# Moving the steady-state stores of value rows to DRAM from the Sync queue to the Pool queue, with semaphores of their own

A Trainium2 kernel in raw Bass, reviewed for correctness before it was run.

## The reference

~~~python
import numpy as np
import jax
import jax.numpy as jnp
def _softmax(x, axis=-1):
    return jax.nn.softmax(x, axis=axis)
def _gelu(x):
    return jax.nn.gelu(x, approximate=True)
def _silu(x):
    return jax.nn.silu(x)
def _sigmoid(x):
    return jax.nn.sigmoid(x)
def _layernorm(x, axis=-1, eps=1e-05):
    m = jnp.mean(x, axis=axis, keepdims=True)
    v = jnp.var(x, axis=axis, keepdims=True)
    return (x - m) / jnp.sqrt(v + eps)
def _scatter_add(tgt, idx, src, axis=0):
    return tgt.at[idx].add(src)
def _segment_sum(src, seg, n):
    return jax.ops.segment_sum(src, seg, n)
kernel_name = 'mk_conv_preact_d1_conv_nhwc512_r2_c3d0ce'
def setup_inputs(seed: int=0):
    np.random.seed(seed)
    _w = jnp.asarray
    def _rec_inputs():
        import jax
        import jax.numpy as jnp
        _gk = jax.random.key(seed)
        x = -0.0003957 + 1 * jax.random.normal(jax.random.fold_in(_gk, 1), (8, 56, 56, 256), jnp.float32)
        return x
    x = _rec_inputs()
    def _L0_conv_setup():
        import jax, jax.numpy as jnp
        import numpy as np
        DIM = 256
        HEADS = 8
        HEAD_DIM = DIM // HEADS
        N_WIN = 7
        TOPK = 4
        SCALE = DIM ** (-0.5)
        def _grid2seq(t, rs):
            B, C, H, W = t.shape
            rh, rw = (H // rs[0], W // rs[1])
            t = t.reshape(B, HEADS, HEAD_DIM, rh, rs[0], rw, rs[1])
            t = t.transpose(0, 1, 3, 5, 4, 6, 2)
            return (t.reshape(B, HEADS, rh * rw, rs[0] * rs[1], HEAD_DIM), rh, rw)
        def _seq2grid(t, rh, rw, rs):
            B, m, nreg, _, d = t.shape
            t = t.reshape(B, m, rh, rw, rs[0], rs[1], d)
            t = t.transpose(0, 1, 6, 2, 4, 3, 5)
            return t.reshape(B, m * d, rh * rs[0], rw * rs[1])
        key = jax.random.key(seed)
        ks = jax.random.split(key, 7)
        B, H, W = (8, 56, 56)
        x = jax.random.normal(ks[0], (B, H, W, DIM), dtype=jnp.float32)
        qkv_w = jax.random.normal(ks[1], (3 * DIM, DIM), dtype=jnp.float32) * DIM ** (-0.5)
        qkv_b = jnp.zeros((3 * DIM,), dtype=jnp.float32)
        lepe_w = jax.random.normal(ks[2], (DIM, 1, 3, 3), dtype=jnp.float32) * 0.1
        lepe_b = jnp.zeros((DIM,), dtype=jnp.float32)
        out_w = jax.random.normal(ks[3], (DIM, DIM), dtype=jnp.float32) * DIM ** (-0.5)
        out_b = jnp.zeros((DIM,), dtype=jnp.float32)
        return {'x': x, 'qkv_w': qkv_w, 'qkv_b': qkv_b, 'lepe_w': lepe_w, 'lepe_b': lepe_b, 'out_w': out_w, 'out_b': out_b}
    _L0_conv_all = _L0_conv_setup()
    _L0_conv_in = {k: v for k, v in _L0_conv_all.items() if k in ('qkv_w', 'qkv_b', 'lepe_w', 'lepe_b', 'out_w', 'out_b')}
    del _L0_conv_all
    return {'x': x, 'L0_conv_qkv_w': _L0_conv_in['qkv_w'], 'L0_conv_qkv_b': _L0_conv_in['qkv_b'], 'L0_conv_lepe_w': _L0_conv_in['lepe_w'], 'L0_conv_lepe_b': _L0_conv_in['lepe_b'], 'L0_conv_out_w': _L0_conv_in['out_w'], 'L0_conv_out_b': _L0_conv_in['out_b']}
def reference(x, L0_conv_qkv_w, L0_conv_qkv_b, L0_conv_lepe_w, L0_conv_lepe_b, L0_conv_out_w, L0_conv_out_b):
    import jax
    import jax.numpy as jnp
    def _L0_conv_ref(x, qkv_w, qkv_b, lepe_w, lepe_b, out_w, out_b):
        import jax, jax.numpy as jnp
        import numpy as np
        DIM = 256
        HEADS = 8
        HEAD_DIM = DIM // HEADS
        N_WIN = 7
        TOPK = 4
        SCALE = DIM ** (-0.5)
        def _grid2seq(t, rs):
            B, C, H, W = t.shape
            rh, rw = (H // rs[0], W // rs[1])
            t = t.reshape(B, HEADS, HEAD_DIM, rh, rs[0], rw, rs[1])
            t = t.transpose(0, 1, 3, 5, 4, 6, 2)
            return (t.reshape(B, HEADS, rh * rw, rs[0] * rs[1], HEAD_DIM), rh, rw)
        def _seq2grid(t, rh, rw, rs):
            B, m, nreg, _, d = t.shape
            t = t.reshape(B, m, rh, rw, rs[0], rs[1], d)
            t = t.transpose(0, 1, 6, 2, 4, 3, 5)
            return t.reshape(B, m * d, rh * rs[0], rw * rs[1])
        xc = x.transpose(0, 3, 1, 2)
        N, C, H, W = xc.shape
        rs = (H // N_WIN, W // N_WIN)
        qkv = jnp.einsum('nchw,oc->nohw', xc, qkv_w) + qkv_b[None, :, None, None]
        q, k, v = jnp.split(qkv, 3, axis=1)
        def pool(t):
            t = t.reshape(N, C, N_WIN, rs[0], N_WIN, rs[1])
            return t.mean(axis=(3, 5))
        q_r = jax.lax.stop_gradient(pool(q)).transpose(0, 2, 3, 1).reshape(N, N_WIN * N_WIN, C)
        k_r = jax.lax.stop_gradient(pool(k)).reshape(N, C, N_WIN * N_WIN)
        a_r = q_r @ k_r
        _, idx_r = jax.lax.top_k(a_r, TOPK)
        idx_r = jnp.broadcast_to(idx_r[:, None], (N, HEADS, N_WIN * N_WIN, TOPK))
        qs, rh, rw = _grid2seq(q, rs)
        ks_, _, _ = _grid2seq(k, rs)
        vs, _, _ = _grid2seq(v, rs)
        bsz, nh, kv_nreg, kv_rsz, hd = ks_.shape
        q_nreg = qs.shape[2]
        idx = idx_r[:, :, :, :, None, None]
        key_g = jnp.take_along_axis(ks_[:, :, None], idx, axis=3)
        val_g = jnp.take_along_axis(vs[:, :, None], idx, axis=3)
        key_g = key_g.reshape(bsz, nh, q_nreg, TOPK * kv_rsz, hd)
        val_g = val_g.reshape(bsz, nh, q_nreg, TOPK * kv_rsz, hd)
        attn = jnp.einsum('bhnqd,bhnkd->bhnqk', qs * SCALE, key_g)
        attn = jax.nn.softmax(attn, axis=-1)
        out = jnp.einsum('bhnqk,bhnkd->bhnqd', attn, val_g)
        out = _seq2grid(out, rh, rw, rs)
        lepe = jax.lax.conv_general_dilated(v, lepe_w, window_strides=(1, 1), padding='SAME', feature_group_count=DIM, dimension_numbers=('NCHW', 'OIHW', 'NCHW'))
        lepe = lepe + lepe_b[None, :, None, None]
        out = out + lepe
        out = jnp.einsum('nchw,oc->nohw', out, out_w) + out_b[None, :, None, None]
        return out.transpose(0, 2, 3, 1)
    def _gn(v, G=32, eps=1e-05):
        B_, H_, W_, C_ = v.shape
        g = v.reshape(B_, H_, W_, G, C_ // G)
        m = jnp.mean(g, axis=(1, 2, 4), keepdims=True)
        s = jnp.var(g, axis=(1, 2, 4), keepdims=True)
        return ((g - m) / jnp.sqrt(s + eps)).reshape(v.shape)
    def _ln_c(v, eps=1e-06):
        m = jnp.mean(v, axis=-1, keepdims=True)
        s = jnp.var(v, axis=-1, keepdims=True)
        return (v - m) / jnp.sqrt(s + eps)
    def _ln_t(v, eps=1e-05):
        m = jnp.mean(v, axis=-1, keepdims=True)
        s = jnp.var(v, axis=-1, keepdims=True)
        return (v - m) / jnp.sqrt(s + eps)
    def _to_tokens(v):
        B_, H_, W_, C_ = v.shape
        return v.reshape(B_, H_ * W_, C_)
    def _from_tokens(t, like):
        return t.reshape(like.shape)
    x = x + _L0_conv_ref(_gn(x), L0_conv_qkv_w, L0_conv_qkv_b, L0_conv_lepe_w, L0_conv_lepe_b, L0_conv_out_w, L0_conv_out_b)
    return x
_drawn_inputs = setup_inputs
def setup_inputs(seed=0):
    import zlib
    import numpy as np
    out = dict(_drawn_inputs(seed))
    spreads = {'L0_conv_qkv_b': (0.0, 0.1), 'L0_conv_lepe_b': (0.0, 0.1), 'L0_conv_out_b': (0.0, 0.1)}
    factors = {}
    for name, (base, spread) in spreads.items():
        noise = np.random.default_rng([zlib.crc32(name.encode()), seed]).standard_normal(out[name].shape)
        drawn = base * np.exp(spread * noise) if base else spread * noise
        out[name] = jnp.asarray(drawn.astype(out[name].dtype))
    for name, factor in factors.items():
        out[name] = (out[name] * factor).astype(out[name].dtype)
    return out
~~~

## The kernel before

This version passed the check below.

Parts that the change does not touch are left out, as marked.

~~~python
from contextlib import ExitStack
import concourse.bass as bass
from concourse import mybir
F32 = mybir.dt.float32
U32 = mybir.dt.uint32
ALU = mybir.AluOpType
ACT = mybir.ActivationFunctionType
AX = mybir.AxisListType
P = 128
NB, H, W, C = 8, 56, 56, 256
HEADS, HD = 8, 32
NWIN, TOPK = 7, 4
RS = H // NWIN
RT = RS * RS
NREG = NWIN * NWIN
ROW = RS * W
TOK = H * W
KC = C // P
HG = P // HD
KEYS = TOPK * RT
CH = KEYS // P
PADW = W + 2
TWO = PADW + W
GROUP = C // 32
EPS = 1e-5
SCALE = C ** -0.5
TAPS = 9
MID_TAP = 4
OUTER_TAPS = [t for t in range(TAPS) if t != MID_TAP]
LAST = NWIN - 1
GROUPS = {0: NWIN}
LAST_TAP = KC * (TAPS - 1) - KC
V_SLOTS = 4
K_SLOTS = 2
Q_RING = 2
X_RING = 2 * NWIN
LEPE_RING = 4
BANDS = NWIN + 1
EARLY_BANKS = 6
ALL = NB * NREG
ROWS = NB * NWIN
KV_LEAD = NWIN
Q_LEAD = 2
TAP_LEAD = 1
MID_LEAD = 2
NORM_LEAD = NWIN + 1
STAT_LEAD = 2 * NWIN
LOAD_LEAD = 2 * NWIN + 1
STEPS = ROWS + 1
TAIL = ROWS - NWIN
LATE_GROUPS = ((5, 12, 19), (26, 33, 40), (6, 13, 20), (27, 34, 41), (8, 15, 22), (29, 36, 43), (10, 17),
               (24, 31, 38), (45, 47))
LATE = [g for group in LATE_GROUPS for g in group]
LATE_AT = {TAIL: (0,), TAIL + 1: (1,), TAIL + 2: (2,), TAIL + 3: (3,), TAIL + 4: (4,), TAIL + 5: (5, 6),
           TAIL + 6: (7, 8)}
LATE_SETS = 3
LATE_SLOTS = 3
QUARTERS = 2 * KC
DUO = 2
HALF = ROW // 2
# ... lines 61 to 72 left out
DUOS = list(duos())
DUO_OF = {first + i: h for h, (first, n) in enumerate(DUOS) for i in range(n)}
BODIES = [(h, [first + i - 1 for i in range(n) if first + i]) for h, (first, n) in enumerate(DUOS)]
# ... lines 76 to 90 left out
def step_kind(s):
    if s >= TAIL:
        return "tail"
    if s % NWIN == 0:
        return "first"
    if s % NWIN == LAST:
        return "last"
    return "short" if s - 1 in LATE else "full"
def late_rows(s):
    return [g for i in LATE_AT.get(s, ()) for g in LATE_GROUPS[i]]
def early_order():
    for n in range(NWIN):
        yield from (("v", n, 0), ("v", n, 1))
        if n:
            yield from (("vt", n - 1, 0), ("vt", n - 1, 1))
        if n == 4:
            yield "rm", 0, 0
    yield from (("vt", LAST, 0), ("vt", LAST, 1), ("q", 0, 0), ("q", 0, 1))
    for n in range(NWIN):
        yield from (("k", n, 0), ("k", n, 1))
def step_order(s):
    n, qn = s + KV_LEAD, s + Q_LEAD
    v0, v1, k0, k1, vt0, vt1 = ((kind, n, m) for kind in ("v", "k", "vt") for m in range(2))
    o0, o1, q0, q1 = ("out", s - 1, 0), ("out", s - 1, 1), ("q", qn, 0), ("q", qn, 1)
    kind = step_kind(s)
# ... lines 116 to 125 left out
def pieces(key):
    if key[0] == "vt":
        return 1, 3
    if key[0] == "rm":
        return 2 * KC, 1
    return QUARTERS, 2
def quotas(h, slots):
    if not is_duo(h) or not slots:
        return [0] * (2 * len(slots))
    return [4, 5, 4, 0] if len(slots) == DUO else [4, 0]
def fill_plan():
    order = [(s, [key for key in step_order(s) if is_row(key[1])]) for s in range(STEPS)]
# ... lines 138 to 140 left out
    for h, slots in BODIES:
        places = []
        quota = quotas(h, slots)
        for f, enough in enumerate(quota):
            slot = slots[f // 2]
            if f == len(quota) - 1 or not enough:
                done = slot + 1 if f % 2 else slot + 0.5
                goal = sum(load[:int(done // NWIN)]) + (load[int(done // NWIN)] * (done % NWIN) / NWIN
                                                        if done < STEPS * NWIN else 0)
            else:
                goal = spent + enough
            place = []
            while at < len(stream):
# ... lines 154 to 157 left out
                if place and place[-1][0] == key:
                    place[-1] = (key, place[-1][1], i + 1)
                else:
                    place.append((key, i, i + 1))
                spent += weight
# ... lines 163 to 168 left out
PLAN = fill_plan()
def ended(h, f):
    if not 0 <= h < len(PLAN) or f >= len(PLAN[h]):
        return []
    return [key for key, _, last in PLAN[h][f] if last == pieces(key)[0]]
# ... lines 174 to 187 left out
def attention_kernel(nc, x, w_qkv, w_out, b_qkv, b_out, w_tap, b_tap, ident_d, group_d, v_dram, spill, out):
    place, early_chunks = chunk_places()
    with ExitStack() as ctx:
        def sb(name, shape, dt=F32):
            return ctx.enter_context(nc.sbuf_tensor(name, shape, dt))
        def sem(name):
            return ctx.enter_context(nc.semaphore(name))
# ... lines 195 to 206 left out
        lepe = sb("lepe", [P, KC, LEPE_RING, ROW])
        v_band = sb("v_band", [P, BANDS, KC, RS + 2, PADW])
        v_stage = sb("v_stage", [TWO, 2, 4, C])
        resid = sb("resid", [P, 2, KC, ROW])
        probs = sb("probs", [P, HG, KEYS])
# ... lines 212 to 222 left out
        var2 = sb("var2", [P, KC])
        rstd = sb("rstd", [P, KC])
        neg_half = sb("neg_half", [P, KC])
        shift = sb("shift", [P, KC])
        shift_sum = sb("shift_sum", [P, KC])
        x_sum = sb("x_sum", [P, KC, NREG])
        xn_sum = sb("xn_sum", [P, KC, NREG])
        qk_mean = sb("qk_mean", [P, 2 * KC, NREG])
        affinity = qk_mean[0:NREG, 0, :]
        top = sb("top", [NREG, 8])
        top_idx = sb("top_idx", [NREG, 8], U32)
        idx_row = sb("idx_row", [1, TOPK * NREG], U32)
        s_bank = ctx.enter_context(nc.psum_tensor("s_bank", [P, HG, 512], F32))
        pt_bank = ctx.enter_context(nc.psum_tensor("pt_bank", [P, 512], F32))
        o_bank = ctx.enter_context(nc.psum_tensor("o_bank", [P, 512], F32))
        chunk_bank = [ctx.enter_context(nc.psum_tensor(f"chunk_bank{i}", [P, 512], F32)) for i in range(2)]
        early_bank = [chunk_bank[0][:, :], chunk_bank[1][:, :], s_bank[:, 0, :], s_bank[:, 1, :], s_bank[:, 2, :],
                      pt_bank[:, :]]
        ident_in, weights_in, idx_in = map(sem, ("ident_in", "weights_in", "idx_in"))
        x_loaded = [sem(f"x_loaded{i}") for i in range(X_RING)]
        v_stored = [sem(f"v_stored{i}") for i in range(2)]
        v_sel_in = [sem(f"v_sel_in{i}") for i in range(V_SLOTS)]
        resid_in = [sem(f"resid_in{i}") for i in range(2)]
        out_stored = [sem(f"out_stored{i}") for i in range(2)]
        spilled = sem("spilled")
        late_in = [sem(f"late_in{i}") for i in range(LATE_SETS * LATE_SLOTS)]
        late_x_in = [sem(f"late_x_in{i}") for i in range(LATE_SETS * LATE_SLOTS)]
        late_stored = [sem(f"late_stored{i}") for i in range(LATE_SETS)]
        chunk_full = [sem(f"chunk_full{i}") for i in range(EARLY_BANKS)]
        chunk_free = [sem(f"chunk_free{i}") for i in range(EARLY_BANKS)]
        dve_self = sem("dve_self")
        setup_done, zeros_done, edges_clear = sem("setup_done"), sem("zeros_done"), sem("edges_clear")
        x_read, early_normed, row_normed = sem("x_read"), sem("early_normed"), sem("row_normed")
        mean_full, var_full, aff_full, aff_taken, mean_taken, var_eps = map(
            sem, ("mean_full", "var_full", "aff_full", "aff_taken", "mean_taken", "var_eps"))
        mean_done, var_done, rstd_ready, scale_ready = map(
            sem, ("mean_done", "var_done", "rstd_ready", "scale_ready"))
        sums_ready, means_evac, top_done = map(sem, ("sums_ready", "means_evac", "top_done"))
        halo_done, mid_done, lepe_step, lepe_rows = map(sem, ("halo_done", "mid_done", "lepe_step", "lepe_rows"))
        k_sel_done = sem("k_sel_done")
        scores_done, max_done, exp_done, inv_done, o_normed = map(
            sem, ("scores_done", "max_done", "exp_done", "inv_done", "o_normed"))
        recips_done, recips_turned, recips_evac = map(sem, ("recips_done", "recips_turned", "recips_evac"))
        probs_turned, probs_t_evac, attn_done, o_row_done = map(
            sem, ("probs_turned", "probs_t_evac", "attn_done", "o_row_done"))
        def side(at, n):
            return o_bank[:, at:at + n]
        def image_work(h):
            for slot in BODIES[h][1]:
                s, rc = divmod(slot, NWIN)
                if s % NWIN == LAST and is_row(s + STAT_LEAD) and rc in (1, 3):
                    return True
                if step_kind(s) == "first" and rc == 5:
                    return True
            return False
        def turn_bank(h, j):
            return o_bank if j == 2 and not image_work(h) else pt_bank
        late_x = k_all[:, 0, :, :].rearrange("p k t -> p (k t)").rearrange("p (i r) -> p i r", r=ROW)
        def late_set(i):
# ... lines 282 to 289 left out
        def bank_of(kind, n, k):
            return early_bank[place[kind, n, k][0]]
        def wait_bank(eng, kind, n, k):
            i, before = place[kind, n, k]
            if before:
                eng.wait_ge(chunk_free[i], before)
        def wait_full(eng, kind, n, k):
            i, before = place[kind, n, k]
            eng.wait_ge(chunk_full[i], before + 1)
        def wait_taken(eng, kind, n, k):
            i, before = place[kind, n, k]
            eng.wait_ge(chunk_free[i], before + 1)
        def full(kind, n, k):
            return chunk_full[place[kind, n, k][0]]
        def free(kind, n, k):
            return chunk_free[place[kind, n, k][0]]
        def x_reads(n):
            return KC * (n + 1) if n < NWIN else KC * NWIN + 2 * KC * (n - NWIN + 1)
        def wait_x(eng, n):
            eng.wait_ge(x_loaded[n % X_RING], 16 * (n // X_RING + 1))
        def by_region(flat):
            return flat.rearrange("p (g r c) -> p r g c", g=NWIN, r=RS)
        def by_image(flat):
            return flat.rearrange("p (r g c) -> p r g c", r=RS, g=NWIN)
        def in_image(flat):
            return flat.rearrange("p (r c) -> p r c", c=W)
        N_WEIGHTS = 7
        def chosen(engine, r, n):
            first = TOPK * (r % NREG)
            words = nc.values_load_multi_w_load_instructions(
                idx_row[0:1, first:first + n * TOPK], engines=[engine], min_val=0, max_val=NREG - 1,
                skip_runtime_bounds_check_because="max_index gives one of the 49 regions")[1]
            return {r + i: words[TOPK * i:TOPK * (i + 1)] for i in range(n)}
        block = ctx.enter_context(nc.Block())
        @block.sync
        def _(sp):
            def store_values(n):
                b, rr = divmod(n, NWIN)
                for m in range(2):
                    wait_taken(sp, "vt", n, m)
                if b >= 2 and rr == 0:
                    sp.wait_ge(attn_done, NREG * (b - 1))
                for h in range(2):
                    sp.dma_start(v_dram[b % 2, h:RS:2, rr * W:(rr + 1) * W, :].rearrange("q t d -> t q d"),
                                 v_stage[PADW * h:PADW * h + W, n % 2, :, :]).then_inc(v_stored[n % 2], 16)
            value_regions = {}
            def select_values(r):
                b = r // NREG
                if r % NREG == 0:
                    sp.wait_ge(idx_in, 16 * (b + 1))
                if r % NWIN in GROUPS:
                    value_regions.update(chosen(mybir.EngineType.SP, r, GROUPS[r % NWIN]))
                reg = value_regions.pop(r)
                if r % NREG == 0:
                    n = b * NWIN + LAST
                    sp.wait_ge(v_stored[0], 32 * (n // 2 + 1))
                    sp.wait_ge(v_stored[1], 32 * ((n + 1) // 2))
                if r >= V_SLOTS:
                    sp.wait_ge(attn_done, r - V_SLOTS + 1)
                kept = v_dram[(r // NREG) % 2]
                for j in range(TOPK):
                    half = RT * (j % 2)
                    sp.dma_start(v_sel[half:half + RT, r % V_SLOTS, j // 2, :],
                                 kept[:, bass.ds(reg[j] * RS, RS), :]).then_inc(v_sel_in[r % V_SLOTS], 16)
            def load_index(b):
                sp.wait_ge(top_done, b + 1)
                if b:
                    sp.wait_ge(k_sel_done, NREG * b - NWIN + 1)
                sp.dma_start(idx_row[:], top_idx[:, 0:TOPK]).then_inc(idx_in, 16)
            sp.dma_start(ident[:], ident_d).then_inc(ident_in, 16)
            sp.dma_start(group[:], group_d).then_inc(weights_in, 16)
            sp.dma_start(bqkv[:], b_qkv).then_inc(weights_in, 16)
            sp.dma_start(taps[:], w_tap).then_inc(weights_in, 16)
            sp.dma_start(btap[:], b_tap).then_inc(weights_in, 16)
            sp.dma_start(wqkv[:], w_qkv.rearrange("(k p) o -> p k o", p=P)).then_inc(weights_in, 16)
            sp.dma_start(wout[:], w_out.rearrange("(k p) o -> p k o", p=P)).then_inc(weights_in, 16)
            sp.dma_start(bout[:], b_out).then_inc(weights_in, 16)
            for n in range(NWIN):
                store_values(n)
                if n == 3:
                    load_index(0)
            select_values(0)
            select_values(1)
            for s in range(STEPS):
                rr, kv = s % NWIN, s + KV_LEAD
                for rc in range(NWIN):
                    r = s * NWIN + rc
                    if rc == 4 and rr == LAST and is_row(kv):
                        store_values(kv)
                    if is_region(r + 2):
                        select_values(r + 2)
                    if rc == 0 and rr == 1 and is_row(kv - 1):
                        store_values(kv - 1)
                    if rc == 1 and rr == LAST and is_row(kv):
                        load_index(kv // NWIN)
                    if rc == 6 and rr not in (0, LAST) and is_row(kv):
                        store_values(kv)
            for i in range(2):
                sp.wait_ge(out_stored[i], 16 * (ROWS // 2))
            for i in range(LATE_SETS):
                sp.wait_ge(late_stored[i], 16 * (len(LATE_GROUPS) // LATE_SETS))
        @block.gpsimd
        def _(pool):
            key_regions = {}
            def gather_keys(r):
                b = r // NREG
                if r % NREG == 0:
                    pool.wait_ge(idx_in, 16 * (b + 1))
                if r % NWIN in GROUPS:
                    key_regions.update(chosen(mybir.EngineType.Pool, r, GROUPS[r % NWIN]))
                if r % NREG == 0:
                    wait_taken(pool, "k", b * NWIN + LAST, 0)
                    wait_taken(pool, "k", b * NWIN + LAST, 1)
                reg = key_regions.pop(r)
                if r >= K_SLOTS:
                    pool.wait_ge(scores_done, r - K_SLOTS + 1)
                for j in range(TOPK):
                    last = pool.tensor_copy(k_sel[:, r % K_SLOTS, :, RT * j:RT * (j + 1)],
                                            k_all[:, b % 2, :, bass.ds(reg[j] * RT, RT)])
                last.then_inc(k_sel_done, 1)
            def take_region(r):
                g, rc = divmod(r, NWIN)
                h = DUO_OF[r]
                pool.wait_ge(o_normed, h + 1)
                if rc == 0:
                    pool.wait_ge(lepe_rows, g + 1)
                cols = slice(RS * rc, RS * (rc + 1))
                cells = lepe[:, :, g % LEPE_RING, :].rearrange("p k (r c) -> p k r c", c=W)[:, :, :, cols]
                pool.tensor_tensor(cells, o_norm[:, r - DUOS[h][0], :].rearrange("p (k r c) -> p k r c", k=KC, r=RS),
                                   cells, ALU.add).then_inc(o_row_done, 1)
            def mid_tap(n, k):
                wait_taken(pool, "v", n, k)
                if n >= LEPE_RING and k == 0:
                    if n - LEPE_RING in LATE:
                        wait_full(pool, "out", n - LEPE_RING, 0)
                        pool.wait_ge(spilled, 16 * (sorted(LATE).index(n - LEPE_RING) + 1))
                    else:
                        wait_full(pool, "out", n - LEPE_RING, 1)
                pool.tensor_scalar(in_image(lepe[:, k, n % LEPE_RING, :]),
                                   v_band[:, n % BANDS, k, 1:1 + RS, 1:1 + W], taps[:, k, MID_TAP:MID_TAP + 1],
                                   btap[:, k:k + 1], ALU.mult, ALU.add).then_inc(mid_done, 1)
            def halo(n):
                rr = n % NWIN
                wait_taken(pool, "v", n, 0)
                wait_taken(pool, "v", n, 1)
                if n >= BANDS - 1:
                    pool.wait_ge(lepe_rows, n - BANDS + 2)
                here, above, below = n % BANDS, (n - 1) % BANDS, (n + 1) % BANDS
                if rr:
                    last = pool.tensor_copy(v_band[:, above, :, RS + 1, 1:1 + W], v_band[:, here, :, 1, 1:1 + W])
                else:
                    last = pool.memset(v_band[:, above, :, RS + 1, 1:1 + W], 0.0)
                if rr < LAST:
                    last = pool.tensor_copy(v_band[:, below, :, 0, 1:1 + W], v_band[:, here, :, RS, 1:1 + W])
                else:
                    last = pool.memset(v_band[:, below, :, 0, 1:1 + W], 0.0)
                    if n == ROWS - 1:
                        last = pool.memset(v_band[:, here, :, RS + 1, 1:1 + W], 0.0)
                last.then_inc(halo_done, 1)
            def load_x(n):
                if n >= X_RING:
                    for kind in ("k", "q"):
                        for k in range(KC):
                            wait_full(pool, kind, n - X_RING, k)
                pool.dma_start(xn[:, :, n % X_RING, :], x[n]).then_inc(x_loaded[n % X_RING], 16)
            def image_rstd(b):
                pool.wait_ge(var_eps, b + 1)
                pool.tensor_tensor(rstd[:], var2[:], neg_half[:], ALU.pow).then_inc(rstd_ready, 1)
            def normalize(n, k):
                pool.wait_ge(scale_ready, n // NWIN + 1)
                pool.wait_ge(x_read, x_reads(n))
                row = xn[:, k, n % X_RING, :]
                pool.tensor_scalar(row, row, rstd[:, k:k + 1], shift[:, k:k + 1], ALU.mult, ALU.add
                                   ).then_inc(row_normed, 1)
            def load_resid(g):
                if g >= 2:
                    pool.wait_ge(out_stored[g % 2], 16 * (g // 2))
                if g in LATE:
                    pool.dma_start(resid[:, g % 2, 0, :], x[g, :, 0, :]).then_inc(resid_in[g % 2], 16)
                else:
                    pool.dma_start(resid[:, g % 2, :, :], x[g]).then_inc(resid_in[g % 2], 16)
            def store_row(g):
                wait_taken(pool, "out", g, 0)
                if g in LATE:
                    pool.dma_start(out[g, :, 0, :], resid[:, g % 2, 0, :]).then_inc(out_stored[g % 2], 16)
                else:
                    wait_taken(pool, "out", g, 1)
                    pool.dma_start(out[g], resid[:, g % 2, :, :]).then_inc(out_stored[g % 2], 16)
            def spill_row(g):
                pool.wait_ge(o_row_done, NWIN * (g + 1))
                pool.dma_start(spill[LATE.index(g)], lepe[:, :, g % LEPE_RING, :]).then_inc(spilled, 16)
            def load_late(g):
                i, slot = late_place(g)
                if i < LATE_SETS:
                    wait_full(pool, "q", ROWS - X_RING + slot, 0)
                    wait_full(pool, "q", ROWS - X_RING + slot, 1)
                else:
                    for before in LATE_GROUPS[i - LATE_SETS]:
                        wait_full(pool, "late", before, 1)
                pool.wait_ge(spilled, 16 * (sorted(LATE).index(g) + 1))
                pool.dma_start(xn[:, :, slot, :], spill[LATE.index(g)]).then_inc(late_in[slot], 16)
            def load_late_x(g):
                i, slot = late_place(g)
                if i < LATE_SETS:
                    pool.wait_ge(k_sel_done, NREG * (NB - 1))
                else:
                    pool.wait_ge(late_stored[i % LATE_SETS], 16 * (i // LATE_SETS))
                pool.dma_start(late_x[:, slot, :], x[g, :, 1, :]).then_inc(late_x_in[slot], 16)
# ... lines 498 to 503 left out
            pool.memset(neg_half[:], -0.5).then_inc(zeros_done, 1)
            pool.memset(v_band[:, :, :, :, 0:PADW:PADW - 1].rearrange("p b k r c -> p (b k r) c"), 0.0)
            pool.memset(v_band[:, 0, :, 0, 1:1 + W], 0.0).then_inc(edges_clear, 1)
            pool.wait_ge(zeros_done, 1)
# ... lines 508 to 518 left out
            for h, slots in BODIES:
                for r in regions_of(h + 1):
                    gather_keys(r)
                for i, slot in enumerate(slots):
                    s, rc = divmod(slot, NWIN)
                    rr, kv, xr = s % NWIN, s + KV_LEAD, s + STAT_LEAD
                    if i == min(1, len(slots) - 1):
                        for r in regions_of(h - 1):
                            take_region(r)
                    if rc == 0 and is_row(s + LOAD_LEAD):
                        load_x(s + LOAD_LEAD)
                    elif rc == 1 and is_row(s + MID_LEAD):
                        mid_tap(s + MID_LEAD, 0)
                    elif rc == 2:
                        if is_row(s + MID_LEAD):
                            mid_tap(s + MID_LEAD, 1)
                        if s - 1 in LATE:
                            spill_row(s - 1)
                    elif rc == 3:
                        if rr and is_row(kv):
                            halo(kv)
                        if rr == LAST and is_row(xr):
                            image_rstd(xr // NWIN)
                    elif rc == 4 and is_row(s + NORM_LEAD):
                        normalize(s + NORM_LEAD, 1)
                    elif rc == 5:
                        if is_row(s + NORM_LEAD):
                            normalize(s + NORM_LEAD, 0)
                        if is_row(s):
                            load_resid(s)
                    elif rc == 6:
                        if is_row(s - 1):
                            store_row(s - 1)
                        if rr == 0 and is_row(kv):
                            halo(kv)
                    if rc == 1:
                        for i in LATE_AT.get(s - 1, ())[1:]:
                            store_late(i)
                    elif rc == 3:
                        for i in LATE_AT.get(s, ())[:1]:
                            store_late(i)
                    if rc >= 3 and late_rows(s + 1)[rc - 3:rc - 2] and rc < 6:
                        load_late(late_rows(s + 1)[rc - 3])
                    elif rc < 2:
                        for g in (late_rows(TAIL + 5) if s == TAIL + 4 else late_rows(s) if s == TAIL + 6 else [])[
                                rc + 3:rc + 4]:
                            load_late(g)
                            load_late_x(g)
                    if rc >= 4 and late_rows(s + 1)[rc - 4:rc - 3]:
                        load_late_x(late_rows(s + 1)[rc - 4])
        @block.scalar
        def _(act):
            def k_out(n, k):
                if not is_row(n):
                    return
                b, rr = divmod(n, NWIN)
                if b >= 2 and rr == 0:
                    act.wait_ge(k_sel_done, NREG * (b - 1))
                wait_full(act, "k", n, k)
                act.activation(by_region(k_all[:, b % 2, k, rr * ROW:(rr + 1) * ROW]),
                               by_image(bank_of("k", n, k)[:, 0:ROW]), ACT.Identity,
                               bias=bqkv[:, KC + k:KC + k + 1]).then_inc(free("k", n, k), 1)
            def v_out(n, k):
                if not is_row(n):
                    return
                if n >= BANDS and k == 0:
                    act.wait_ge(lepe_rows, n - BANDS + 1)
                wait_full(act, "v", n, k)
                act.activation(v_band[:, n % BANDS, k, 1:1 + RS, 1:1 + W], in_image(bank_of("v", n, k)[:, 0:ROW]),
                               ACT.Identity, bias=bqkv[:, 2 * KC + k:2 * KC + k + 1]).then_inc(free("v", n, k), 1)
            def vt_out(n, m):
                if not is_row(n):
                    return
                if n >= 2:
                    act.wait_ge(v_stored[n % 2], 32 * (n // 2))
                wait_full(act, "vt", n, m)
                bank = bank_of("vt", n, m)
                act.copy(v_stage[:, n % 2, 2 * m:2 * m + 2, :].rearrange("p q c -> p (q c)"), bank[0:TWO, :]
                         ).then_inc(free("vt", n, m), 1)
            def q_out(n, k):
                if not is_row(n):
                    return
                if n >= Q_RING:
                    act.wait_ge(scores_done, NWIN * (n - Q_RING + 1))
                wait_full(act, "q", n, k)
                act.activation(q_all[:, n % Q_RING, k, :, :].rearrange("p g (r c) -> p r g c", r=RS),
                               by_image(bank_of("q", n, k)[:, 0:ROW]), ACT.Identity,
                               bias=bq_scaled[:, k:k + 1], scale=SCALE).then_inc(free("q", n, k), 1)
            def qk_means_out(b):
                wait_full(act, "rm", b * NWIN, 0)
                if b:
                    act.wait_ge(top_done, b)
                for m in range(2 * KC):
                    ins = act.activation(qk_mean[:, m, :], bank_of("rm", b * NWIN, 0)[:, NREG * m:NREG * (m + 1)],
                                         ACT.Identity, bias=bqkv[:, m:m + 1], scale=1.0 / RT)
                ins.then_inc(free("rm", b * NWIN, 0), 1)
            def exp(h, j):
                if not is_duo(h):
                    return
                t = turns_before(h) + j
                act.wait_ge(max_done, t + 1)
                if t >= 2:
                    act.wait_ge(probs_turned, t - 1)
                if j == 0 and h >= 2:
                    act.wait_ge(inv_done, h - 1)
                for i, (u, at) in enumerate(heads_of(h, j)):
                    col = 2 * j + i
                    act.activation(probs[:, 2 * (j % 2) + i, :], s_bank[:, u, KEYS * at:KEYS * (at + 1)], ACT.Exp,
                                   bias=neg_max[:, h % 2, col:col + 1],
                                   accum_out=denom[:, h % 2, col:col + 1]).then_inc(exp_done, 1)
            def probs_t_out(h, j):
                if not is_duo(h):
                    return
                act.wait_ge(probs_turned, turns_before(h) + j + 1)
                if j == 0 and h:
                    act.wait_ge(attn_done, DUOS[h][0])
                act.copy(probs_t[:, j, :], turn_bank(h, j)[:, :]).then_inc(probs_t_evac, 1)
            act.wait_ge(weights_in, 16 * N_WEIGHTS)
            act.wait_ge(setup_done, 1)
            for n in range(NWIN):
                v_out(n, 0)
# ... lines 640 to 643 left out
                if n == 4:
                    qk_means_out(0)
            vt_out(LAST, 0)
            vt_out(LAST, 1)
            q_out(0, 0)
            q_out(0, 1)
# ... lines 650 to 652 left out
            def chunk_out(kind, n, k):
                if kind == "v":
                    v_out(n, k)
                elif kind == "k":
                    k_out(n, k)
                elif kind == "q":
                    q_out(n, k)
                elif kind == "vt":
                    vt_out(n, k)
                elif kind == "rm":
                    qk_means_out(n // NWIN)
            exp(0, 0)
# ... lines 665 to 668 left out
            for h, slots in BODIES[1:]:
                paired = len(slots) == DUO
                left = ended(h - 1, 2) + ended(h - 1, 3) if len(BODIES[h - 1][1]) == DUO else ended(h - 1, 1)
                for key in left[:1]:
                    chunk_out(*key)
# ... lines 674 to 679 left out
                probs_t_out(h, 0)
                if is_duo(h) and not paired:
                    for key in ended(h, 0):
                        chunk_out(*key)
                if is_duo(h) and paired:
# ... lines 685 to 689 left out
                    probs_t_out(h, 2)
                if not is_duo(h):
                    for f in range(2 * len(slots)):
                        if paired and f >= 2:
# ... lines 694 to 697 left out
        def _(dve):
# ... lines 699 to 708 left out
            def outer_tap(n, i):
                if not is_row(n):
                    return
                t, k = OUTER_TAPS[i // KC], i % KC
                if i < KC:
                    dve.wait_ge(halo_done, min(n + 2, ROWS))
                    dve.wait_ge(mid_done, KC * n + k + 1)
                else:
                    dve.wait_ge(lepe_step, tap_at[n, k])
                row = in_image(lepe[:, k, n % LEPE_RING, :])
                ins = dve.scalar_tensor_tensor(
                    row, v_band[:, n % BANDS, k, t // 3:t // 3 + RS, t % 3:t % 3 + W], taps[:, k, t:t + 1], row,
                    ALU.mult, ALU.add)
                if i == LAST_TAP:
                    ins.then_inc(lepe_rows, 1)
                else:
                    tap_count[0] += 1
                    tap_at[n, k] = tap_count[0]
                    ins.then_inc(lepe_step, 1)
            def x_moments(n, k):
                if not is_row(n):
                    return
                b, rr = divmod(n, NWIN)
                if b and rr == 0:
                    dve.wait_ge(mean_done, b)
                wait_x(dve, n)
                dve.bn_stats(stats[:, k, rr, :], xn[:, k, n % X_RING, :]).then_inc(x_read, 1)
            def x_sums(n, k):
                if not is_row(n):
                    return
                b, rr = divmod(n, NWIN)
                if b and rr == 0:
                    dve.wait_ge(sums_ready, b)
                wait_x(dve, n)
                dve.tensor_reduce(x_sum[:, k, rr * NWIN:(rr + 1) * NWIN],
                                  xn[:, k, n % X_RING, :].rearrange("p (r g c) -> p g r c", r=RS, g=NWIN), AX.XY,
                                  ALU.add).then_inc(x_read, 1)
            def normalize(n, k):
# ... lines 747 to 787 left out
            def affinity_out(b):
                dve.wait_ge(aff_full, b + 1)
                dve.tensor_copy(affinity, side(2 * KC * NREG, NREG)[0:NREG, :]).then_inc(aff_taken, 1)
            def choose(b):
                dve.wait_ge(aff_taken, b + 1)
# ... lines 793 to 955 left out
        def _(pe):
# ... lines 957 to 999 left out
            def turn_v(n, m):
# ... lines 1001 to 1003 left out
                wait_taken(pe, "v", n, 1)
                wait_bank(pe, "vt", n, m)
                for q in range(2):
                    at = (1 + 2 * (2 * m + q)) * PADW + 1
                    for k in range(KC):
                        two_rows = v_band[:, n % BANDS, k, :, :].rearrange("p r c -> p (r c)")[:, at:at + TWO]
                        last = pe.transpose(bank_of("vt", n, m)[0:TWO, C * q + P * k:C * q + P * (k + 1)],
                                            two_rows, ident[:])
                last.then_inc(full("vt", n, m), 1)
            def group_means(b):
                if b == 0:
# ... lines 1015 to 1080 left out
            def attend(h):
# ... lines 1082 to 1085 left out
                for i in range(n):
                    r = first + i
                    pe.wait_ge(v_sel_in[r % V_SLOTS], 16 * TOPK * (r // V_SLOTS + 1))
                    for k in range(KC):
                        for c in range(CH):
                            for u in range(HG):
# ... lines 1092 to 1094 left out
                                last = pe.matmul(o_bank[HD * u:HD * (u + 1), P * i + RT * k:P * i + RT * (k + 1)],
                                                 v_sel[:, r % V_SLOTS, c, HD * head:HD * (head + 1)],
                                                 probs_t[:, turn, at:at + RT], start=(c == 0), stop=(c == CH - 1))
                    last.then_inc(attn_done, 1)
            def turn_recips(h):
                pe.wait_ge(recips_done, h + 1)
# ... lines 1101 to 1184 left out
def kernel(x, L0_conv_qkv_w, L0_conv_qkv_b, L0_conv_lepe_w, L0_conv_lepe_b, L0_conv_out_w, L0_conv_out_b):
# ... lines 1186 to 1203 left out
    args = [nc.dram_tensor(f"{n}_dram", list(a.shape), F32, kind="ExternalInput").ap() for n, a in arrays.items()]
    v_dram = nc.dram_tensor("v_dram", [2, RS, NREG * RS, C], F32, kind="Internal").ap()
    spill = nc.dram_tensor("spill", [len(LATE), P, KC, ROW], F32, kind="Internal").ap()
    out = nc.dram_tensor("out_dram", [ROWS, P, KC, ROW], F32, kind="ExternalOutput").ap()
# ... lines 1208 to 1211 left out
~~~

## The change

Value rows are staged in `v_stage` and written to `v_dram`, from which the chosen regions are fetched back into `v_sel`. The first seven rows keep their store on the Sync queue. All later rows are now stored by Pool, so that the Sync queue only loads indices and selects values and is no longer held up by waits for staged rows. Pool's stores count on a new semaphore pair `v_kept`, and a helper `wait_values(eng, n)` picks the right semaphore and count for any row.

~~~diff
--- before.py
+++ after.py
@@ -240,8 +240,9 @@
                       pt_bank[:, :]]
         ident_in, weights_in, idx_in = map(sem, ("ident_in", "weights_in", "idx_in"))
         x_loaded = [sem(f"x_loaded{i}") for i in range(X_RING)]
         v_stored = [sem(f"v_stored{i}") for i in range(2)]
+        v_kept = [sem(f"v_kept{i}") for i in range(2)]
         v_sel_in = [sem(f"v_sel_in{i}") for i in range(V_SLOTS)]
         resid_in = [sem(f"resid_in{i}") for i in range(2)]
         out_stored = [sem(f"out_stored{i}") for i in range(2)]
         spilled = sem("spilled")
@@ -312,8 +313,13 @@
         def by_image(flat):
             return flat.rearrange("p (r g c) -> p r g c", r=RS, g=NWIN)
         def in_image(flat):
             return flat.rearrange("p (r c) -> p r c", c=W)
+        def wait_values(eng, n):
+            if n < NWIN:
+                eng.wait_ge(v_stored[n % 2], 32 * (n // 2 + 1))
+            else:
+                eng.wait_ge(v_kept[n % 2], 32 * ((n - NWIN) // 2 + 1))
         N_WEIGHTS = 7
         def chosen(engine, r, n):
             first = TOPK * (r % NREG)
             words = nc.values_load_multi_w_load_instructions(
@@ -341,10 +347,10 @@
                     value_regions.update(chosen(mybir.EngineType.SP, r, GROUPS[r % NWIN]))
                 reg = value_regions.pop(r)
                 if r % NREG == 0:
                     n = b * NWIN + LAST
-                    sp.wait_ge(v_stored[0], 32 * (n // 2 + 1))
-                    sp.wait_ge(v_stored[1], 32 * ((n + 1) // 2))
+                    wait_values(sp, n - 1)
+                    wait_values(sp, n)
                 if r >= V_SLOTS:
                     sp.wait_ge(attn_done, r - V_SLOTS + 1)
                 kept = v_dram[(r // NREG) % 2]
                 for j in range(TOPK):
@@ -373,18 +379,12 @@
             for s in range(STEPS):
                 rr, kv = s % NWIN, s + KV_LEAD
                 for rc in range(NWIN):
                     r = s * NWIN + rc
-                    if rc == 4 and rr == LAST and is_row(kv):
-                        store_values(kv)
                     if is_region(r + 2):
                         select_values(r + 2)
-                    if rc == 0 and rr == 1 and is_row(kv - 1):
-                        store_values(kv - 1)
                     if rc == 1 and rr == LAST and is_row(kv):
                         load_index(kv // NWIN)
-                    if rc == 6 and rr not in (0, LAST) and is_row(kv):
-                        store_values(kv)
             for i in range(2):
                 sp.wait_ge(out_stored[i], 16 * (ROWS // 2))
             for i in range(LATE_SETS):
                 sp.wait_ge(late_stored[i], 16 * (len(LATE_GROUPS) // LATE_SETS))
@@ -460,8 +460,17 @@
                 pool.wait_ge(x_read, x_reads(n))
                 row = xn[:, k, n % X_RING, :]
                 pool.tensor_scalar(row, row, rstd[:, k:k + 1], shift[:, k:k + 1], ALU.mult, ALU.add
                                    ).then_inc(row_normed, 1)
+            def store_values(n):
+                b, rr = divmod(n, NWIN)
+                for m in range(2):
+                    wait_taken(pool, "vt", n, m)
+                if b >= 2 and rr == 0:
+                    pool.wait_ge(attn_done, NREG * (b - 1))
+                for h in range(2):
+                    pool.dma_start(v_dram[b % 2, h:RS:2, rr * W:(rr + 1) * W, :].rearrange("q t d -> t q d"),
+                                   v_stage[PADW * h:PADW * h + W, n % 2, :, :]).then_inc(v_kept[n % 2], 16)
             def load_resid(g):
                 if g >= 2:
                     pool.wait_ge(out_stored[g % 2], 16 * (g // 2))
                 if g in LATE:
@@ -550,8 +559,12 @@
                         if is_row(s - 1):
                             store_row(s - 1)
                         if rr == 0 and is_row(kv):
                             halo(kv)
+                    if rc == 1 and rr and is_row(kv - 1):
+                        store_values(kv - 1)
+                    elif rc == 5 and rr == LAST and is_row(kv):
+                        store_values(kv)
                     if rc == 1:
                         for i in LATE_AT.get(s - 1, ())[1:]:
                             store_late(i)
                     elif rc == 3:
@@ -589,9 +602,9 @@
             def vt_out(n, m):
                 if not is_row(n):
                     return
                 if n >= 2:
-                    act.wait_ge(v_stored[n % 2], 32 * (n // 2))
+                    wait_values(act, n - 2)
                 wait_full(act, "vt", n, m)
                 bank = bank_of("vt", n, m)
                 act.copy(v_stage[:, n % 2, 2 * m:2 * m + 2, :].rearrange("p q c -> p (q c)"), bank[0:TWO, :]
                          ).then_inc(free("vt", n, m), 1)
~~~

## The check

The check is the build for the chip, then a run in the instruction-level simulator with its race detector on. The run must end, and the outputs must be finite and agree with the reference within bounds. The ways it can end:

A. it passes
B. a data race: two accesses to the same memory (SBUF, PSUM or DRAM) that nothing orders, a PSUM bank conflict among them
C. a semaphore race: a wait that different increments can meet, or an increment or clear that is not ordered with a wait and can change what the wait sees
D. deadlock or hang: instructions wait on each other for ever, whether the build finds the cycle, the simulator stops, or the run times out
E. NaN or inf turns up in an output or on the way
F. wrong values: finite, but they differ from the reference by more than the check allows
G. a read of memory that was never written or still holds another tile's data, or an access out of bounds
H. the build refuses the kernel: no space, an operand or instruction that the hardware rules do not allow, or a check of the builder such as low-precision accumulation
I. the chip stops the program with an error

## The review, before the run

**Coverage of rows.** In Pool, `rc == 1 and rr` stores row s+6 and `rc == 5 and rr == LAST` stores row s+7. Steps 1..6 give rows 7..12 and then 13. Step 7 gives none, and step 8 gives row 14. Steps 48 and 49 end with rows 54 and 55, then nothing. Rows 7..55 are each stored once, in rising order. Rows 0..6 remain in the Sync prologue.

**Counts.** Each row adds 2 × 16 = 32.
- `v_stored`: `wait_values(5)` is 96 (rows 1, 3, 5) and `wait_values(6)` is 128 (rows 0, 2, 4, 6).
- `v_kept[1]`: row 7 gives 32 and row 13 gives 128 (rows 7, 9, 11, 13).
- `v_kept[0]`: row 8 gives 32 and row 12 gives 96.
- At image 2, rows 19 and 20 both ask for 224, seven rows each.
- In `vt_out`, `wait_values(act, n - 2)` equals the old `32 * (n // 2)` for n ≤ 8 and continues correctly at n = 9.

**Two rows in flight on one semaphore.** Row n+2 is stored only after `wait_taken(pool, "vt", n+2, m)`. ACT frees that chunk only after `wait_values(act, n)`. Increments of n+2 therefore cannot stand in for those of n. No semaphore mixes the two queues. Sync's waits at region 49 are also ordered before row 14's increments: Pool at slot 57 has already taken regions whose attention needed later Sync selections.

**`v_stage`.** ACT writes it, and Pool's DMA reads it after both `vt` halves are taken. ACT rewrites it after `wait_values(n - 2)`. Rows 7 and 8 wait for rows 5 and 6 on `v_stored`. Safe.

**`v_dram`.** Reads of image b follow Sync's waits for its last two rows, whose cumulative counts cover the whole image. Overwriting by image b ≥ 2 follows `pool.wait_ge(attn_done, NREG * (b - 1))`. PE raises `attn_done` after waiting for `v_sel_in`, so the reads are finished. Later rows of the image follow in Pool order. The handover from Sync-written image 0 to Pool-written image 2 goes through the same chain.

**Deadlock: the place that deserves the least trust.** Pool now blocks on ACT, ACT's `vt_out` blocks on Pool, and Sync's selection of region 49 blocks on Pool's slot 47.
- Ordinary rows: `vt(s+6)` belongs to step s-1, and `fill_plan` drives that load to its goal around slot 7s-1. Pool waits at slot 7s+1, having already issued `gather_keys` for the next body. PE can reach the chunk without anything further from Pool.
- Last row: the old Sync code stored row 13 before `select_values(48)`, and it ran. PE must therefore issue `vt(13)` before attending region 48. Pool waits at slot 47, in the body of region 48, after gathering the next body's keys and after `normalize(14, 0)`. PE and ACT need nothing later from Pool.
- ACT: `vt_out(n)` falls in step n-7. Its store of n-2 comes at step n-8, rc 1, or earlier, roughly six slots ahead. `vt_out(15)` needs row 13, stored at slot 47.
- `attn_done >= 49` at slot 57 is long met.
- `load_index(1)` at Sync slot 43 precedes the blocking selection at slot 47, so Pool's `idx_in` wait is met.

No cycle closes.

**Legality.** The DMA moves 56 partitions × 4 × 256 fp32 with no cast, from partitions 0 and 58, between SBUF and DRAM. The Trainium skill's DMA page lists plain copies as allowed from GpSimd. The runs are 1 KiB, about 224 descriptors per DMA. Two more semaphores bring the visible count to about 100 of the 256 on the core, of which some are reserved.

**Lost ordering.** Sync no longer learns ACT's progress through the removed stores. Its remaining work waits explicitly on `attn_done`, `top_done`, `k_sel_done` and `idx_in`.

**Numerics and uninitialised reads.** The bytes and destinations are the same. Every value row is complete before its image is selected.

A residual doubt is an elided line that still waits on `v_stored` beyond row 6. The three visible waits were all converted.

Chances: A 86%, B 3%, C 3%, D 5%, E 0.5%, F 1%, G 0.5%, H 0.5%, I 0.5%.

Forecast: A.

## The result

The version passed the check. It also gave the right result on a Trainium2 chip.

## Which parts matter

Each of these was run through the same check:

- the change without its part at lines 345 to 346 (from `sp.wait_ge(v_stored[0], 32 * (n // 2 + 1))`) of the kernel before: deadlocked ("DeadlockException: Deadlock detected! / simulate(): machine quiescent with 42 timeline(s) still parked — deadlock: /   core 0 I-18714: parked on SemWait { wait: SyncWait { sync_type: semaphore, id: 192, ant_name: Some("o_normed"), wait_mode: sem_ge_imm, wait_value: Some(26), wait_reg: None }, receive_overhead_ns: 8 }")

## Why

The change holds because every visible wait on a stored value row names the semaphore that now counts that row, and Pool's new waits come after the Pool work that PE and ACT need in order to satisfy them.

**Counts.** Each row adds 32 through two DMAs.
- The Sync prologue stores rows 0..6, so `v_stored[0]` ends at 128 and `v_stored[1]` at 96, for good.
- Rows 7..55 are stored once each by Pool and count on `v_kept`.
- `wait_values` asks for `32 * ((n - NWIN) // 2 + 1)`: row 12 needs 96 (rows 8, 10, 12), row 13 needs 128 (rows 7, 9, 11, 13), and row 55 needs 800 (25 odd rows).

An unshifted `n // 2 + 1` would ask 128 for row 7, which supplies only 32. That variant was not run.

**The selection gate.** The partial run settles this place. In code order, the waiter is Sync in `select_values(49)`, called at slot 47. The increments it should see are Pool's stores of rows 7..13, at steps 1..6, and these go to `v_kept`.

With the old lines kept, n is 13 and both waits ask `v_stored` for 224, against final values of 128 and 96. Sync therefore stops there. No selection for region 49 is issued, and the attention chain behind it starves. The tool reported a deadlock with 42 timelines parked. The one it names waits for `o_normed` at 26, a symptom that fits a stall soon after image 0. Region 0 gets through, because there n is 6 and the old waits ask for 128 and 96, which the prologue supplies.

**Staging buffer.** `v_stage` has two slots.
- Before writing, ACT runs `wait_values(act, n - 2)`, so the DMAs of row n-2 have landed.
- Before storing, Pool runs `wait_taken(pool, "vt", n, m)` for both halves.
- Row n+2 can add to a semaphore only after ACT has seen row n complete, so one row's increments never stand in for another's.

By the same count, leaving ACT's old wait in place would stop at row 9: it asks `v_stored[1]` for 128 and the semaphore ends at 96. That was not run.

**DRAM reuse.** Image 2 overwrites image 0's half of `v_dram`, now from another queue. `pool.wait_ge(attn_done, NREG * (b - 1))` orders this. PE raises `attn_done` only after waiting on `v_sel_in`, and those loads followed Sync's waits for the whole image. Pool's own earlier `take_region` calls may give the same order: by slot 57, where row 14 is stored, Pool has waited on `o_normed` for regions of image 1. Dropping the line was not run, so the runs do not say whether it is needed.

**Position of Pool's waits.** The store of row 13 comes at slot 47. Pool has by then gathered keys for the next body and issued `normalize(14, 0)`. The old Sync code stored row 13 before `select_values(48)` and passed, so PE issued that row's `vt` work before attending region 48. A much earlier store could park Pool ahead of work that PE needs; no such placement was run.

**Not settled.** No run leaves out the ACT wait or the `attn_done` wait, or moves the Pool stores, so whether each is needed rests on the code alone. No timing is shown, so the runs do not say whether the change is faster.

## On a chip

This version also gave the right result on a Trainium2 chip, so a simulator pass is not the only evidence. It leaves open the timing of descriptor generation: by the Trainium skill's SBUF page, DMAs issued from GpSimd can be held back while VectorE runs in a 2-port perf mode. By the code, that delays the `v_kept` increments without weakening the waits that order them.

## The review in hindsight

The forecast was right. The deciding step was the count table, which split rows 0..6 on `v_stored` from rows 7..55 on `v_kept` and checked the counts at rows 5, 6, 7, 8, 12, 13, 19 and 20. The partial run confirms the point: with the old Sync waits left in place, the kernel deadlocks.

The last-row argument was also well built. It used the fact that the earlier version stored row 13 before `select_values(48)` and passed, which, with the printed wait on `v_sel_in` in `attend`, fixes PE's order without the elided parts of PE's code.

The review put its least trust in the placement of Pool's waits, and argued that from the code. Its closing doubt was an unconverted wait on `v_stored`. That is the same kind of omission that the partial run shows to be fatal.

The review also ordered Sync's waits at region 49 before row 14's increments, through attention progress at slot 57. That is a separate point from the count. The `wait_values(act, n - 2)` in `vt_out(14)` requires row 12 to be complete before row 14 is staged, so the count of 96 cannot be reached by row 14 in row 12's place. It does not order Sync's wait before row 14's increments, but ending C of the check covers an increment that is not ordered with a wait only if it can also change what the wait sees.

## What to carry to other kernels

When a producer moves to another queue and gets a new semaphore, list every wait on the old one and compute its largest target against the increments that remain. In the partial run the old waits ask for 128 and 96 at the first image, which the prologue supplies, and for 224 at the second, on semaphores that end at 128 and 96. The kernel deadlocked, and the tool named a distant wait, on `o_normed`. By the Trainium skill's DMA page, two DMAs in flight on one semaphore can fill each other's count, so also check, for each wait on a shared semaphore, that the DMAs counted beyond its target are issued in an order that follows a wait for all the DMAs within it. Here the two DMAs of one row share one target, and the next row on that semaphore follows ACT's wait for both.
